# A change to a kernel

A Trainium2 kernel in raw Bass. Each change is traced through the code before it is run; then its result is given, and at the end why.

## The inputs

From the reference program:

~~~python
kernel_name = 'mk_cond_seq_d2_seqx_r4_04f29e'
~~~

The reference program's inputs, by name, type and shape:

~~~text
x: float32 [8, 512, 256]
itok_B_0_7: int32 [8]
itok_B_34_63: int32 [8]
fside_Bx16xSxS_0: float32 [8, 16, 512, 512]
mask_Bx1xSxS_bk0: bool [8, 1, 512, 512]
L0_cond_Wi: float32 [8, 256, 1024]
L0_cond_bi: float32 [8, 1024]
L0_cond_Wo: float32 [8, 1024, 256]
L0_cond_bo: float32 [8, 256]
L0_cond_gamma: float32 [8, 256]
L0_cond_beta: float32 [8, 256]
L1_cond_W_ada: float32 [256, 512]
L1_cond_b_ada: float32 [512]
L1_cond_Wq: float32 [256, 256]
L1_cond_bq: float32 [256]
L1_cond_Wk: float32 [256, 256]
L1_cond_bk: float32 [256]
L1_cond_Wv: float32 [256, 256]
L1_cond_bv: float32 [256]
L1_cond_Wo: float32 [256, 256]
L1_cond_bo: float32 [256]
L1_cond_W1: float32 [256, 1024]
L1_cond_b1: float32 [1024]
L1_cond_W2: float32 [1024, 256]
L1_cond_b2: float32 [256]
L1_cond_g2: float32 [256]
L1_cond_beta2: float32 [256]
~~~

## The kernel

This version passes the check below. Parts that the changes do not touch are left out, as marked.

~~~python
from contextlib import ExitStack
import concourse.bass as bass
from concourse import mybir
F32 = mybir.dt.float32
F32R = mybir.dt.float32r
BF16 = mybir.dt.bfloat16
I32 = mybir.dt.int32
U8 = mybir.dt.uint8
ALU = mybir.AluOpType
ACT = mybir.ActivationFunctionType
AX = mybir.AxisListType
B, S, D, I, H, HD = 8, 512, 256, 1024, 16, 16
NT = S // 128
NK = D // 128
NM = I // 128
VW = HD + 1
PT = 16 * 3
NEG = -1.0e30
TERMS = [(0, 0), (0, 1), (0, 2), (1, 0), (1, 1), (1, 2), (2, 0), (2, 1)]
NP3 = len(TERMS)
# ... lines 21 to 35 stand in the diff
        self.e, self.passed = e, {}
    def wait_ge(self, sem, n):
        if n > self.passed.get(sem.name, 0):
            self.e.wait_ge(sem, n)
            self.passed[sem.name] = n
def rows(a):
    return a.rearrange("(t p) d -> p t d", p=128)
def kpn(a):
    return a.rearrange("(k p) n -> p k n", p=128)
def bc(a, n):
    return a.unsqueeze(1).broadcast_to([128, n, D])
def advance(steps, n):
    for _ in range(n):
        if next(steps, "end") == "end":
            return
def drain(steps):
    for _ in steps:
        pass
def turned_bank(n):
    return n % 3 if n < MORE else (n - MORE - 1) % 4
def turned_depth(n):
    return 3 if n < MORE else 4
def evac_on_act(n):
    return n < ALONE or n % 5 in ON_ACT
def evacs(n):
# ... lines 61 to 67 left out
def program(nc, x, x_t, itok, tstep, bias, mask, Wi, bi, Wo0, bo0, gam, bet, Wada, bada, Wq, bq, Wk, bk, Wv, bv,
            Wo, bo, W1, b1, W2, b2, g2, be2, ident, freqs, out):
    with ExitStack() as ctx:
        def sem(name):
            return ctx.enter_context(nc.semaphore(name))
        def dram(name, shape, dt):
            return nc.dram_tensor(name, shape, dt, kind="Internal").ap()
        def sbuf(stack, name, shape, dt=F32):
            return stack.enter_context(nc.sbuf_tensor(f"t_{name}", shape, dt))
        def psum(stack, name, shape):
            return stack.enter_context(nc.psum_tensor(name, shape, F32))
        sc_qk = dram("sc_qk", [B, 2, 128, NP3, NK, S], BF16)
        sc_v = dram("sc_v", [B, 128, NT, H * VW], F32)
        sc_x2 = dram("sc_x2", [B, 128, NT, D], F32)
        sc_ss = dram("sc_ss", [B, 2 * D], F32)
        sc_c = dram("sc_c", [B, 128, NT, D], F32)
# ... lines 84 to 86 left out
        d_b = [sem(f"d_b{i}") for i in range(NB)]
        d_q, d_m, d_vb, d_o = ([sem(f"d_{n}{i}") for i in range(2)] for n in ("q", "m", "vb", "o"))
        d_cw, d_rb = sem("d_cw"), sem("d_rb")
# ... lines 90 to 93 left out
        v_idb, v_hTl, v_woh, v_wi0, v_wo0, v_xT0, v_x2Tl, v_r1, v_y1, v_x2, v_qr, v_v, v_wsm, v_bq, v_one, v_ang, v_exr, v_emo, v_ch = (
# ... lines 95 to 97 left out
        p_sc, p_T, p_pv, p_ct = (sem(f"p_{n}") for n in ("sc", "T", "pv", "ct"))
        a_exp, a_ev, a_cv, a_mb, a_cw = (sem(f"a_{n}") for n in ("exp", "ev", "cv", "mb", "cw"))
        v_max, v_ev, v_C, v_na, v_nd, v_vz = (sem(f"v_{n}") for n in ("max", "ev", "C", "na", "nd", "vz"))
        g_M, g_n, g_cw = (sem(f"g_{n}") for n in ("M", "n", "cw"))
        p_cT, p_prj, p_lT, p_up, p_dn = (sem(f"p_{n}") for n in ("cT", "prj", "lT", "up", "dn"))
        a_cTh, a_lTh, a_gel2, a_fTh = (sem(f"a_{n}") for n in ("cTh", "lTh", "gel2", "fTh"))
        v_cTl, v_lTl, v_x3, v_hl, v_fTl, v_os = (sem(f"v_{n}") for n in ("cTl", "lTl", "x3", "hl", "fTl", "os"))
# ... lines 105 to 110 left out
        with ExitStack() as st:
# ... lines 112 to 114 left out
            wi_f, wo_f = sbuf(st, "wi_f", [128, NK, I]), sbuf(st, "wo_f", [128, NM, D])
            wi_s = [sbuf(st, f"wi{n}", [128, NK, I], F32R) for n in "hl"]
            xt = sbuf(st, "xt", [128, NK, S])
            xT = [sbuf(st, f"xT{n}", [128, NK, S], F32R) for n in "hl"]
            wo_s = [sbuf(st, f"wo{n}", [128, NM, D], F32R) for n in "hl"]
            hT = [sbuf(st, f"hT{n}", [128, NM, S], F32R) for n in "hl"]
            xs = [sbuf(st, f"x{i}", [128, NT, D]) for i in range(2)]
            itk = sbuf(st, "itk", [1, B], I32)
            tsb = sbuf(st, "tsb", [128, B], I32)
            frq = sbuf(st, "frq", [128, 1])
            em = sbuf(st, "em", [128, 8, 2 * B])
            bis = [sbuf(st, f"bi{i}", [128, NM]) for i in range(2)]
            ob = [sbuf(st, f"ob{i}", [128, 3, D]) for i in range(2)]
            xb = [sbuf(st, f"xb{i}", [128, NT, D]) for i in range(2)]
            r1, y1 = sbuf(st, "r1", [128, NT, D]), sbuf(st, "y1", [128, NT, D])
            x2T = [sbuf(st, f"x2T{n}", [128, NK, S], F32R) for n in "hl"]
            wsm = {n: [sbuf(st, f"w{n}{p}", [128, NK, D], F32R) for p in "hl"] for n in "qkv"}
            stt, mv, rs = sbuf(st, "stt", [128, NT, 6]), [sbuf(st, f"mv{i}", [128, NT, 2]) for i in range(2)], [sbuf(st, f"rs{i}", [128, NT]) for i in range(2)]
            bqk = sbuf(st, "bqk", [128, 2, NK])
            bvb = sbuf(st, "bvb", [128, D])
            ss = sbuf(st, "ss", [128, B, 2 * D])
            x2 = [sbuf(st, f"x2{i}", [128, NT, D]) for i in range(2)]
            v17 = sbuf(st, "v17", [128, NT, H, VW])
            qf, qr = ([sbuf(st, f"{n}{i}", [128, NK, S]) for i in range(2)] for n in ("qf", "qr"))
            parts = [sbuf(st, f"parts{i}", [128, 3, NK, S], BF16) for i in range(2)]
            wstage = {"q": y1, "k": r1, "v": xb[1]}
            wad, bad, emo = qf[0], qr[0][0:B, 0, :], qr[0][0:B, 1, :]
        with ExitStack() as st:
            psS = [psum(st, f"psS{i}", [128, 512]) for i in range(3)]
            psT = [psum(st, f"psT{i}", [128, NT, 128]) for i in range(3)]
            psV = psum(st, "psV", [128, 512])
            psT.append(psum(st, "psT3", [128, NT, 128]))
# ... lines 147 to 153 stand in the diff
            pt = [sbuf(st, f"pt{i}", [128, NT, S]) for i in range(EARLY)]
# ... lines 155 to 171 stand in the diff
            psH2 = [psum(st, f"psH2{i}", [128, 512]) for i in range(2)]
            psO2 = psum(st, "psO2", [128, NT, D])
            ccs, cxs = [sbuf(st, "cin1", [128, NT, D])], [sbuf(st, "rin1", [128, NT, D])]
# ... lines 175 to 197 stand in the diff
                e.dma_start(dst, src).then_inc(signal, 16)
            load(d_id, idf[:, :], ident)
            load(d_it, itk[:, :], itok.rearrange("(a b) -> a b", a=1))
            load(d_xt, xt[:, :, :], kpn(x_t[0]))
            load(d_c, tsb[:, :], tstep.rearrange("(a b) -> a b", a=1).broadcast_to([128, B]))
            load(d_c, frq[:, :], freqs)
            P.wait_ge(d_it, 16)
            expert = {0: e.value_load(itk[0:1, 0:1], min_val=0, max_val=7)}
            def ix(b):
                return bass.ds(expert[b], 1)
            def load_bi(b):
                load(d_bi[b % 2], bis[b % 2][:, :], bi[ix(b), :, :].rearrange("e p m -> (e p) m"))
            def load_small(b):
                for n, a in enumerate((bo0, gam, bet)):
                    load(d_s[b % 2], ob[b % 2][:, n, :], a[ix(b), :].broadcast_to([128, D]))
            def load_x(b):
                load(d_x[b % 2], xs[b % 2][:, :, :], rows(x[b]))
            for i in range(4):
                sl = slice(i * I // 4, (i + 1) * I // 4)
                load(d_wi0[i], wi_f[:, :, sl], Wi[ix(0), :, sl].rearrange("e (k p) i -> p (e k) i", p=128))
            load_bi(0)
            load(d_wo, wo_f[:, :, :], Wo0[ix(0), :, :].rearrange("e (m p) n -> p (e m) n", p=128))
            load_x(0)
            load_small(0)
            P.wait_ge(d_c, 32)
            load(d_w, wad[:, :, :], kpn(Wada))
            load(d_w, bad, bada.rearrange("(a n) -> a n", a=1).broadcast_to([B, 2 * D]))
            load(d_w, bqk[:, 0, :], bq)
            load(d_w, bqk[:, 1, :], bk)
            load(d_w, bvb[:, :], bv.rearrange("(a n) -> a n", a=1).broadcast_to([128, D]))
            load(d_w, wstage["q"][:, 0:NK, :], kpn(Wq))
            load(d_w, wstage["k"][:, 0:NK, :], kpn(Wk))
            load(d_w, wstage["v"][:, 0:NK, :], kpn(Wv))
# ... lines 231 to 235 left out
            def next_xt(b):
                if b < B:
# ... lines 238 to 240 left out
                    load(d_xt, xt[:, :, :], kpn(x_t[b]))
            def next_wi(b):
                if b < B:
                    P.wait_ge(v_wi0, 2)
                    P.wait_ge(g_wil, b + 1)
                    load(d_wi, wi_f[:, :, :], Wi[ix(b), :, :].rearrange("e (k p) i -> p (e k) i", p=128))
            def next_wo(b):
                if b < B:
                    P.wait_ge(v_wo0, 2)
                    P.wait_ge(g_wol, b + 1)
                    load(d_wo, wo_f[:, :, :], Wo0[ix(b), :, :].rearrange("e (m p) n -> p (e m) n", p=128))
# ... lines 252 to 264 left out
            def store_parts(b, n):
# ... lines 266 to 268 left out
                for a in range(3):
                    g = slice(3 * a, min(3 * a + 3, NP3))
                    k = g.stop - g.start
                    load(d_p[n], dst[:, g, :], src[:, 0:k, :] if n else src[:, a:a + 1, :].broadcast_to([128, k, NK * S]))
            def store_v(b):
                P.wait_ge(v_one, 1)
                P.wait_ge(v_v, 4 * (b + 1))
                load(d_v, sc_v[b], v17[:, :, :, :].rearrange("p t h v -> p t (h v)"))
            def store_x2(b):
                P.wait_ge(v_x2, b + 1)
                load(d_x2[b % 2], sc_x2[b], x2[b % 2][:, :, :])
            next_xt(1)
            next_wi(1)
            next_wo(1)
            next_x(2)
            next_bi(2)
            next_xt(2)
            next_wi(2)
            P.wait_ge(v_emo, 1)
            load(d_ss, sc_ss[:, :], emo)
            P.wait_ge(d_ss, 16)
            load(d_ssb, ss[:, :, :], sc_ss.unsqueeze(0).broadcast_to([128, B, 2 * D]))
            def load_bias(u):
                if u >= NB:
                    P.wait_ge(p_T, 4 * (u - NB) + 4)
                load(d_b[u % NB], bt[u % NB][:, :, :], bias[u // H, u % H])
            def load_qk(n):
                b, half = divmod(n, 2)
                P.wait_ge(p_sc, 32 * (n - 1))
                if b < 2 or n < 4:
                    for w in range(2):
                        P.wait_ge(d_p[w], PT * (b + 1))
# ... lines 301 to 309 stand in the diff
                load(d_vb[b % 2], vs[b % 2][:, :, :, :].rearrange("p t h v -> p t (h v)"), sc_v[b])
            def first_attention_loads():
                P.wait_ge(g_wil, B + 1)
                load_bias(0)
                P.wait_ge(g_wol, B + 1)
                load_bias(1)
                P.wait_ge(p_hid, NM * B)
                load_mask(0)
                load_qk(0)
                load_v(0)
            for i in range(1, B):
                next_wo(i + 1)
                next_x(i + 2)
                next_bi(i + 2)
                next_small(i + 1)
                next_xt(i + 2)
                next_wi(i + 2)
                if i == B - 1:
                    first_attention_loads()
                if i >= 2:
                    store_parts(i - 2, 0)
                    store_parts(i - 2, 1)
                    store_v(i - 2)
                store_x2(i - 1)
            def first_stage_over():
                P.wait_ge(v_v, 4 * B)
                P.wait_ge(g_p2, 2 * B)
                P.wait_ge(v_x2Tl, NK * B)
            def attention_loads(n):
                nonlocal nextb
                while nextb < min(UNITS, n // NT + NB) and n >= 4 * (nextb - NB) + 3 + LAG + 1:
                    load_bias(nextb)
                    nextb += 1
                if n == 44:
                    store_parts(B - 1, 0)
                    store_parts(B - 1, 1)
                if n == 48:
                    first_stage_over()
                    P.wait_ge(d_p[0], PT * B)
                    P.wait_ge(d_p[1], PT * B)
                    P.wait_ge(d_v, 16 * B)
# ... lines 351 to 360 stand in the diff
                    load(d_rb, b1c[:, :], b1)
                if n < N and n % 32 == (4 if n > 32 else FIRST) and n // 32 + 1 < 2 * B:
                    if n // 32 == 0:
                        first_stage_over()
                    load_qk(n // 32 + 1)
                if n < N and n % 64 == (22 if n < 64 else 12) and n // 64 + 1 < B:
# ... lines 367 to 381 stand in the diff
            def load_x2(b):
                load(d_r[b % 2], cxs[b % 2][:, :, :], sc_x2[b])
            P.wait_ge(p_down, NT * B)
            for u in range(2, NB):
                load_bias(u)
            nextb, at = NB, 0
            while at < FIRST_TILES:
                attention_loads(at)
                at += 1
            steps = iter(MIX)
            for step in range(15):
                if step == 4:
                    store_parts(B - 2, 0)
                    store_parts(B - 2, 1)
                if step == 6:
                    store_v(B - 2)
                if step == 7:
                    store_x2(B - 1)
                if step == 14:
                    store_v(B - 1)
                for _ in range(MIX[step]):
                    attention_loads(at)
                    at += 1
            while at <= N + LAG - 1:
                attention_loads(at)
                at += 1
            P.wait_ge(p_T, N)
            load_ctx(1)
            load_x2(1)
            while at < N + 40:
# ... lines 412 to 418 left out
            for b in range(B):
                if b:
                    P.wait_ge(v_os, b)
                    load(d_out[(b - 1) % 2], rows(out[b - 1]), os_[(b - 1) % 2][:, :, :])
# ... lines 423 to 428 left out
            for i in range(2):
                hs = slice(2 * i, 2 * i + 2)
                P.wait_ge(v_os, B + i)
                load(d_out[(B - 1) % 2], rows(out[B - 1])[:, hs, :], os_[(B - 1) % 2][:, hs, :])
            P.wait_ge(d_out[0], 16 * B // 2)
            P.wait_ge(d_out[1], 16 * (B // 2 + 1))
        def tensor_program(e):
# ... lines 436 to 445 left out
            def hidden(b, m):
# ... lines 447 to 455 left out
                mm3(psH[m % NH][:, :], [([w[:, kk, ms] for w in wi_s], [z[:, kk, :] for z in xT]) for kk in range(NK)], p_hid)
            def down(b, t):
# ... lines 458 to 464 left out
                mm3(psO[:, t, :], [([z[:, m, ts] for z in hT], [w[:, m, :] for w in wo_s]) for m in range(NM)], p_down,
                    each=[(v_hTl, 8 * b + m + 1) for m in range(NM)])
            def turn_x2(b):
# ... lines 468 to 470 left out
                for kk in range(NK):
# ... lines 472 to 475 left out
            def qkv(b):
                for n, w in enumerate("qk"):
                    for mt in range(NK):
                        ms = slice(mt * 128, (mt + 1) * 128)
                        P.wait_ge(v_wsm, n + 1)
                        P.wait_ge(v_x2Tl, NK * (b + 1))
                        if n:
                            P.wait_ge(a_qf, 4 * b + mt + 1)
                        mm3(psQ[mt][:, :], [([u[:, kk, ms] for u in wsm[w]], [z[:, kk, :] for z in x2T]) for kk in range(NK)], p_q)
                        yield
                for half in range(2):
                    for t in (2 * half, 2 * half + 1):
# ... lines 488 to 490 left out
                        mm3(psQ[half][:, (t % 2) * D:(t % 2 + 1) * D],
                            [([z[:, kk, ts] for z in x2T], [u[:, kk, :] for u in wsm["v"]]) for kk in range(NK)], p_v)
# ... lines 493 to 499 left out
            def first_stage():
                for i in range(B):
                    for m in range(NM):
# ... lines 503 to 511 left out
            def first_stage_end():
                for _ in qkv(B - 2):
# ... lines 514 to 517 left out
                for _ in qkv(B - 1):
                    yield
                yield
            def scores(n):
                u, t = divmod(n, NT)
                b, h = divmod(u, H)
                g = u // 8
                s = psS[n % NS][:, :]
                P.wait_ge(v_max, n - NS + 1)
                if not on_pool(u):
                    P.wait_ge(a_mb, NT * (b + 1))
                    P.wait_ge(v_idb, 1)
                    e.matmul(s, idb[:, :], mb[b % 2][:, t, :], start=True, stop=False)
                P.wait_ge(d_q[g % 2], 32 * (g // 2 + 1))
                e.matmul(s, qs[g % 2][:, h % 8, t * 128:(t + 1) * 128], ks[g % 2][:, h % 8, :], start=on_pool(u), stop=True).then_inc(p_sc, 1)
            def turn_p(n):
# ... lines 534 to 540 left out
                for kk in range(NT):
                    ins = e.transpose(psT[turned_bank(n)][:, kk, :], bt[u % NB][:, t, kk * 128:(kk + 1) * 128], idf[:, :])
                ins.then_inc(p_T, 1)
            def context(gi, kk):
# ... lines 545 to 551 left out
                for g in range(4):
                    u = 4 * gi + g
                    ins = e.matmul(psV[32 * g:32 * g + VW, :], vs[b % 2][:, kk, u % H, :], pt[u % NP][:, kk, :], start=kk == 0, stop=kk == NT - 1)
# ... lines 555 to 561 left out
            def attention(n):
                if n == 19:
                    P.wait_ge(v_v, NT * B)
                if n < N:
                    scores(n)
                if 0 <= n - LAG < N:
                    turn_p(n - LAG)
                for kk in range(NT):
                    m = n - LAG - CLAG - PSTEP * kk
                    if 0 <= m < N and m % 16 == 15:
                        context(m // 16, kk)
                m = n - LAG - CLAG - 2 - 3 * PSTEP
                if 0 <= m < N and m % 16 == 15:
                    turn_c_out(m // 16)
            def turn(src, signal):
                for kk in range(NK):
# ... lines 578 to 585 left out
            def turn_l(b):
# ... lines 587 to 589 left out
                turn(hl[b % 2], p_lT)
            def project(b, t):
                ts = slice(t * 128, (t + 1) * 128)
                P.wait_ge(v_cTl, b + 1)
                P.wait_ge(g_cw, 1)
                P.wait_ge(v_x3, b)
                mm3(psA2[:, t, :], [([z[:, kk, ts] for z in (lT if b == 1 else cT)], [u[:, kk, :] for u in wl["o"]]) for kk in range(NK)], p_prj)
            def up(b, m):
                ms = slice(m * 128, (m + 1) * 128)
                P.wait_ge(g_cw, 5)
                P.wait_ge(v_lTl, b + 1)
                P.wait_ge(a_gel2, 8 * b + m - 1)
                mm3(psH2[m % 2][:, :], [([w[:, kk, ms] for w in wl["1"]], [z[:, kk, :] for z in lT]) for kk in range(NK)], p_up)
            def down2(b, t):
                ts = slice(t * 128, (t + 1) * 128)
                P.wait_ge(g_cw, 9)
                P.wait_ge(v_os, b)
                mm3(psO2[:, t, :], [([z[:, m, ts] for z in fT], [w[:, m, :] for w in wl["2"]]) for m in range(NM)], p_dn,
                    each=[(v_fTl, 8 * b + m + 1) for m in range(NM)])
# ... lines 609 to 616 left out
            for k in MIX:
                advance(tail, 1)
                for _ in range(k):
                    attention(at)
                    at += 1
            while at <= N + LAG - 1:
                attention(at)
                at += 1
            P.wait_ge(v_max, N)
            turn_c(0)
            while at <= N + LAG + CLAG + 3 * PSTEP - 1:
                attention(at)
                at += 1
            P.wait_ge(a_ev, evacs(N - 1)[0])
            P.wait_ge(v_ev, evacs(N - 1)[1])
# ... lines 632 to 634 left out
            while at < N + 40:
# ... lines 636 to 641 left out
            for b in range(B):
                for m in range(NM):
# ... lines 644 to 654 left out
        def scalar_program(e):
            P = Port(e)
            def copy(dst, src, signal):
                e.activation(dst, src, ACT.Copy).then_inc(signal, 1)
            def split_xt(b):
                P.wait_ge(d_xt, 16 * (b + 1))
                P.wait_ge(p_hid, 8 * b)
                for h in range(1):
                    copy(xT[0][:, :, :], xt[:, :, :], a_xTh)
            def split_wi(b):
                if b == 0:
                    for i in range(4):
                        sl = slice(i * I // 4, (i + 1) * I // 4)
                        P.wait_ge(d_wi0[i], 16)
                        copy(wi_s[0][:, :, sl], wi_f[:, :, sl], a_wih)
                else:
                    P.wait_ge(d_wi, 16 * b)
                    P.wait_ge(p_hid, 8 * b)
                    copy(wi_s[0][:, :, :], wi_f[:, :, :], a_wih)
            def split_wo0():
                P.wait_ge(d_wo, 16)
                for i in range(4):
                    sl = slice(i * D // 4, (i + 1) * D // 4)
                    copy(wo_s[0][:, :, sl], wo_f[:, :, sl], a_woh)
            def split_small():
                P.wait_ge(d_w, 128)
                for n in "qkv":
                    copy(wsm[n][0][:, :, :], wstage[n][:, 0:NK, :], a_wsm)
            def hidden(b, m):
# ... lines 684 to 690 left out
                copy(hT[0][:, m, :], f[:, :], a_hTh)
            def turn_x2(b):
                for kk in range(NK):
                    P.wait_ge(p_x2T, NK * b + kk + 1)
                    P.wait_ge(p_v, 4 * b)
                    copy(x2T[0][:, kk, :], psQ[kk][:, :], a_x2Th)
            def low(b, n):
                P.wait_ge(v_qr, 2 * b + n + 1)
                P.wait_ge(g_p2, 2 * b + n - 1)
                copy(parts[n][:, 1, :, :], qr[n][:, :, :], a_p1)
            def qkv(b):
                for n, scale in enumerate((0.25, 1.0)):
                    for mt in range(NK):
# ... lines 704 to 707 left out
                        e.activation(qf[n][:, mt, :], psQ[mt][:, :], ACT.Identity, bias=bqk[:, n, mt:mt + 1], scale=scale).then_inc(a_qf, 1)
# ... lines 709 to 711 left out
                    copy(parts[n][:, 0, :, :], qf[n][:, :, :], a_p0)
                    if n:
                        low(b, 0)
                for half in range(2):
                    if half == 0:
                        low(b, 1)
                    yield
            def embedding():
# ... lines 720 to 723 left out
                e.activation(ex, sn, ACT.Exp, scale=-1.0).then_inc(a_sin, 1)
                P.wait_ge(a_sin, 2)
                e.activation(em[:, 7, :], sn, ACT.Gelu)
            def first_stage():
                split_xt(0)
                split_wi(0)
                for i in range(B):
                    for m in range(NM):
# ... lines 732 to 745 left out
            def first_stage_end():
                for _ in qkv(B - 2):
                    yield
                yield
                turn_x2(B - 1)
                yield
                for _ in qkv(B - 1):
                    yield
                yield
            def exps(n):
                p = bt[n // NT % NB][:, n % NT, :]
                P.wait_ge(v_max, n + 1)
                e.activation(p, p, ACT.Exp, bias=nm[:, n % 16:n % 16 + 1], scale=-1.0).then_inc(a_exp, 1)
            def evac(n):
                u, t = divmod(n, NT)
                P.wait_ge(p_T, n + 1)
                if u >= NP:
                    P.wait_ge(p_pv, (u - NP) // 4 + 1)
                elif u >= EARLY:
                    P.wait_ge(v_v, NT * B)
                    P.wait_ge(g_p2, 2 * B)
                copy(pt[u % NP][:, :, t * 128:(t + 1) * 128], psT[turned_bank(n)][:, :, :], a_ev)
            def context_out(gi):
                P.wait_ge(p_pv, gi + 1)
                P.wait_ge(p_ct, gi)
                copy(cv[:, :], psV[:, :], a_cv)
            def read_mask(b, t):
                P.wait_ge(d_m[b % 2], 16 * (b // 2 + 1))
# ... lines 774 to 784 stand in the diff
                if n < N and n // 64 + 1 < B and n % 4 == 1 and 33 <= n % 64 < 49:
                    read_mask(n // 64 + 1, n % 64 // 4 - 8)
                if 0 <= n - LAG < N and evac_on_act(n - LAG):
                    evac(n - LAG)
                if 0 <= n - XLAG < N:
                    exps(n - XLAG)
                m = n - LAG - CLAG - PSTEP * (NT - 1)
                if 0 <= m < N and m % 16 == 15:
                    context_out(m // 16)
            def turn_c(b):
                P.wait_ge(p_cT, b + 1)
                if b != 1:
                    P.wait_ge(p_prj, NT * b)
                copy((lT if b == 1 else cT)[0][:, :, :], psX2[:, :, :], a_cTh)
            def turn_l(b):
                P.wait_ge(p_lT, b + 1)
                P.wait_ge(p_up, 8 * b)
                P.wait_ge(p_prj, 2 * NT)
                copy(lT[0][:, :, :], psX2[:, :, :], a_lTh)
            def up(b, m):
                f = chf[m % 3]
                k = 8 * b + m
                P.wait_ge(p_up, k + 1)
                P.wait_ge(d_rb, 80)
                P.wait_ge(v_fTl, k // 8 * 8 + m - 2 if m >= 3 else (k - 2 if b else 0))
# ... lines 810 to 812 left out
                copy(fT[0][:, m, :], f[:, :], a_fTh)
# ... lines 814 to 822 left out
            for k in MIX:
                advance(tail, 1)
                for _ in range(k):
                    attention(at)
                    at += 1
            while at <= N + LAG - 1:
# ... lines 829 to 831 left out
            while at <= N + LAG + CLAG + 3 * PSTEP - 1:
# ... lines 833 to 837 left out
            while at < N + 40:
# ... lines 839 to 841 left out
            for b in range(B):
                for m in range(NM):
# ... lines 844 to 848 left out
        def vector_program(e):
            P = Port(e)
            chained = 0
            def chain(ins):
                nonlocal chained
                chained += 1
                ins.then_inc(v_ch, 1)
                return chained
            def low(dst, src, high, signal):
                e.tensor_tensor(dst, src, high.bitcast(F32), ALU.subtract).then_inc(signal, 1)
            def layernorm(src, dst, st, mv, rs, scale, shift, source, ready, varied, rooted, signal):
                P.wait_ge(*source)
                for t in range(NT):
                    k = chain(e.bn_stats(st[:, t, :], src[:, t, :]))
                    yield
                P.wait_ge(v_ch, k)
                for t in range(NT):
                    ins = e.bn_aggr(mv[:, t, :], st[:, t, :])
                    if t < NT - 1:
                        chain(ins)
# ... lines 869 to 872 left out
                for t in range(NT):
                    k = chain(e.scalar_tensor_tensor(out=dst[:, t, :], in0=src[:, t, :], scalar=mv[:, t, 0:1], in1=scale, op0=ALU.subtract, op1=ALU.mult))
                    yield
                P.wait_ge(*rooted)
                P.wait_ge(v_ch, k)
                for t in range(NT):
                    ins = e.scalar_tensor_tensor(out=dst[:, t, :], in0=dst[:, t, :], scalar=rs[:, t:t + 1], in1=shift, op0=ALU.mult, op1=ALU.add)
                    if t < NT - 1:
                        chain(ins)
# ... lines 882 to 884 left out
            def embedding():
                e_, n_, r_, w_ = (em[:, i, 0:B] for i in range(4))
                sc_ = [em[:, 4, 0:B], em[:, 4, B:2 * B]]
                def step(ins):
                    P.wait_ge(v_ch, chain(ins))
                P.wait_ge(d_c, 32)
                step(e.tensor_copy(w_, tsb[:, :]))
                step(e.tensor_scalar(e_, w_, 0.01, None, ALU.mult))
                step(e.tensor_scalar(n_, e_, 4097.0, None, ALU.mult))
# ... lines 894 to 897 left out
                step(e.scalar_tensor_tensor(out=w_, in0=n_, scalar=-100.0, in1=w_, op0=ALU.mult, op1=ALU.add))
                yield
                step(e.scalar_tensor_tensor(out=w_, in0=r_, scalar=-100.0, in1=w_, op0=ALU.mult, op1=ALU.add))
                step(e.scalar_tensor_tensor(out=e_, in0=w_, scalar=0.01, in1=e_, op0=ALU.mult, op1=ALU.add))
                step(e.tensor_scalar(e_, e_, 4000.0, None, ALU.mult))
                step(e.tensor_scalar(e_, e_, frq[:, 0:1], None, ALU.mult))
                yield
                for c in range(2):
                    step(e.tensor_scalar(n_, e_, 0.15915494309189535, 0.25 * c, ALU.mult, ALU.add))
# ... lines 907 to 909 left out
                    step(e.scalar_tensor_tensor(out=r_, in0=n_, scalar=-6.28125, in1=e_, op0=ALU.mult, op1=ALU.add))
                    step(e.scalar_tensor_tensor(out=r_, in0=n_, scalar=-0.0019350051879882812, in1=r_, op0=ALU.mult, op1=ALU.add))
                    step(e.scalar_tensor_tensor(out=r_, in0=n_, scalar=-3.0199159819e-07, in1=r_, op0=ALU.mult, op1=ALU.add))
# ... lines 913 to 917 left out
                bad1 = chain(e.tensor_scalar(bad[:, 0:D], bad[:, 0:D], 1.0, None, ALU.add))
# ... lines 919 to 922 left out
                step(e.reciprocal(ex, ex))
                e.tensor_tensor(ex, ex, sn, ALU.mult).then_inc(v_exr, 1)
                yield
                P.wait_ge(p_emb, 1)
                P.wait_ge(v_ch, bad1)
                e.tensor_tensor(emo, psQ[0][0:B, :], bad, ALU.add).then_inc(v_emo, 1)
            def split_small():
                P.wait_ge(d_w, 128)
                e.tensor_scalar(bqk[:, 0, :], bqk[:, 0, :], 0.25, None, ALU.mult).then_inc(v_bq, 1)
                for i, n in enumerate("qkv"):
                    P.wait_ge(a_wsm, i + 1)
                    low(wsm[n][1][:, :, :], wstage[n][:, 0:NK, :], wsm[n][0][:, :, :], v_wsm)
            def hidden(b, m):
                P.wait_ge(a_hTh, 8 * b + m + 1)
                low(hT[1][:, m, :], psH[m % NH][:, :], hT[0][:, m, :], v_hTl)
            def turn_x2(b):
                for kk in range(NK):
                    P.wait_ge(a_x2Th, NK * b + kk + 1)
                    low(x2T[1][:, kk, :], psQ[kk][:, :], x2T[0][:, kk, :], v_x2Tl)
            def split_wo(b):
                if b == 0:
                    for i in (0, 2):
                        sl = slice(i * D // 4, (i + 1) * D // 4)
                        P.wait_ge(a_woh, i + 1)
                        low(wo_s[1][:, :, sl], wo_f[:, :, sl], wo_s[0][:, :, sl], v_wo0)
# ... lines 948 to 951 left out
            def norms(b):
# ... lines 953 to 960 left out
                def ready2():
                    P.wait_ge(p_x2T, NK * (b - 1))
# ... lines 963 to 971 left out
            def qkv(b):
# ... lines 973 to 976 left out
                for half in range(2):
                    for t in (2 * half, 2 * half + 1):
# ... lines 979 to 981 left out
                        e.tensor_tensor(v17[:, t, :, 0:HD], psQ[half][:, (t % 2) * D:(t % 2 + 1) * D].rearrange("p (h d) -> p h d", d=HD),
                                        bvb[:, :].rearrange("p (h d) -> p h d", d=HD), ALU.add).then_inc(v_v, 1)
                    yield
            def first_stage():
                P.wait_ge(a_xTh, 1)
                low(xT[1][:, :, :], xt[:, :, :], xT[0][:, :, :], v_xT0)
                for i in (0, 2):
                    sl = slice(i * I // 4, (i + 1) * I // 4)
                    P.wait_ge(a_wih, i + 1)
                    low(wi_s[1][:, :, sl], wi_f[:, :, sl], wi_s[0][:, :, sl], v_wi0)
                e.memset(v17[:, :, :, HD:VW], 1.0).then_inc(v_one, 1)
                for i in range(B):
                    side = norms(i - 1) if i else embedding()
                    advance(side, 1 if i else 0)
                    for m in range(NM):
# ... lines 997 to 1025 left out
            def read_any(b):
                P.wait_ge(v_max, 64 * b + NT)
                P.wait_ge(v_nd, b - 1)
                e.tensor_scalar(na[b % 2][:, :], nm[:, 0:NT], -0.5 * NEG, None, ALU.is_lt).then_inc(v_na, 1)
            def scores(n):
                u, t = divmod(n, NT)
                s = psS[n % NS][:, :]
                P.wait_ge(p_sc, n + 1)
                P.wait_ge(d_b[u % NB], 16 * (u // NB + 1))
                if on_pool(u):
                    P.wait_ge(g_M, masks(u, t // 2))
                P.wait_ge(a_exp, n - 15)
                if n % 64 >= 16 and n % 16 < NT:
                    P.wait_ge(v_na, n // 64 + 1)
                e.tensor_tensor_reduce(bt[u % NB][:, t, :], s, bt[u % NB][:, t, :], -1.0, 3.0e38, ALU.add, ALU.min, nm[:, n % 16:n % 16 + 1]).then_inc(v_max, 1)
            def evac(n):
                u, t = divmod(n, NT)
                P.wait_ge(p_T, n + 1)
                if u >= NP:
                    P.wait_ge(p_pv, (u - NP) // 4 + 1)
                elif u >= EARLY:
                    P.wait_ge(v_v, NT * B)
                    P.wait_ge(g_p2, 2 * B)
                e.tensor_copy(pt[u % NP][:, :, t * 128:(t + 1) * 128], psT[turned_bank(n)][:, :, :]).then_inc(v_ev, 1)
            def context_out(gi):
                b, hg = divmod(gi, 4)
                P.wait_ge(p_ct, gi + 1)
                P.wait_ge(g_n, b)
                e.tensor_copy(cr[:, :, 4 * hg:4 * hg + 4, :], psC[:, :, :, 0:VW]).then_inc(v_C, 1)
                if hg == 3:
# ... lines 1056 to 1064 stand in the diff
                    P.wait_ge(a_qf, 4 * B)
                    e.memset(psV[:, :], 0.0).then_inc(v_vz, 1)
                if n < N and n % 64 == 7:
                    read_any(n // 64)
                if n < N:
                    scores(n)
                if 0 <= n - LAG < N and not evac_on_act(n - LAG):
                    evac(n - LAG)
                m = n - LAG - CLAG - 2 - 3 * PSTEP
                if 0 <= m < N and m % 16 == 15:
                    context_out(m // 16)
            def turn_c(b):
                P.wait_ge(a_cTh, b + 1)
                dst = lT if b == 1 else cT
                low(dst[1][:, :, :], psX2[:, :, :], dst[0][:, :, :], v_cTl)
            def turn_l(b):
                P.wait_ge(a_lTh, b + 1)
                low(lT[1][:, :, :], psX2[:, :, :], lT[0][:, :, :], v_lTl)
            def residual(b):
                P.wait_ge(g_xbo, b + 1)
                P.wait_ge(p_prj, NT * (b + 1))
                P.wait_ge(v_os, b - 1)
                e.tensor_tensor(x3[b % 2][:, :, :], psA2[:, :, :], cxs[b % 2][:, :, :], ALU.add).then_inc(v_x3, 1)
            def norms2(b):
                def ready():
                    P.wait_ge(p_lT, b - 1)
                    P.wait_ge(d_rb, 80)
                yield from layernorm(x3[b % 2], hl[b % 2], cstt, cmv, crs, rb[:, 1, :], rb[:, 2, :], (v_x3, b + 1), ready, (v_var3, b + 1), (g_rs3, b + 1), v_hl)
            def up(b, m):
                P.wait_ge(a_fTh, 8 * b + m + 1)
                low(fT[1][:, m, :], chf[m % 3][:, :], fT[0][:, m, :], v_fTl)
            def store(b):
# ... lines 1097 to 1099 left out
                e.tensor_tensor(os_[b % 2][:, :, :], psO2[:, :, :], x3[b % 2][:, :, :], ALU.add).then_inc(v_os, 1)
            def store_last():
                b = B - 1
                for i in range(2):
# ... lines 1104 to 1107 left out
                    e.tensor_tensor(os_[b % 2][:, hs, :], psO2[:, hs, :], x3[b % 2][:, hs, :], ALU.add).then_inc(v_os, 1)
# ... lines 1109 to 1120 left out
            for k in MIX:
                advance(tail, 1)
                for _ in range(k):
# ... lines 1124 to 1126 left out
            while at <= N + LAG - 1:
# ... lines 1128 to 1130 left out
            while at <= N + LAG + CLAG + 3 * PSTEP - 1:
# ... lines 1132 to 1137 left out
            while at < N + 40:
                attention(at)
                at += 1
            for b in range(B):
# ... lines 1142 to 1147 left out
                for m in range(NM):
# ... lines 1149 to 1160 left out
        def gpsimd_program(e):
            P = Port(e)
            rooted = 1
            def low(dst, src, high, signal):
                e.tensor_tensor(dst, src, high.bitcast(F32), ALU.subtract).then_inc(signal, 1)
# ... lines 1166 to 1172 left out
            def split_wo(b):
                if b == 0:
                    for i in (1, 3):
                        sl = slice(i * D // 4, (i + 1) * D // 4)
                        P.wait_ge(a_woh, i + 1)
                        low(wo_s[1][:, :, sl], wo_f[:, :, sl], wo_s[0][:, :, sl], g_wol)
                else:
                    P.wait_ge(v_woh, b)
                    P.wait_ge(p_down, NT * b)
                    low(wo_s[1][:, :, :], wo_f[:, :, :], wo_s[0][:, :, :], g_wol)
# ... lines 1183 to 1189 left out
            def split_xt(b):
                P.wait_ge(a_xTh, b + 1)
                P.wait_ge(p_hid, 8 * b)
                low(xT[1][:, :, :], xt[:, :, :], xT[0][:, :, :], g_xTl)
            def split_wi(b):
                P.wait_ge(a_wih, 4 + b)
                P.wait_ge(p_hid, 8 * b)
                low(wi_s[1][:, :, :], wi_f[:, :, :], wi_s[0][:, :, :], g_wil)
# ... lines 1198 to 1201 left out
                    e.tensor_tensor(parts[n][:, 2, :, :], qr[n][:, :, :], parts[n][:, 1, :, :], ALU.subtract).then_inc(g_p2, 1)
            def first_stage():
                for i in (1, 3):
                    sl = slice(i * I // 4, (i + 1) * I // 4)
                    P.wait_ge(a_wih, i + 1)
                    low(wi_s[1][:, :, sl], wi_f[:, :, sl], wi_s[0][:, :, sl], g_wil)
                for i in range(B):
                    split_wo(i)
                    add_bo(i)
                    if i:
                        root(rs[0], mv[0], 1e-12, (v_var1, i), g_rs1)
                    if i + 1 < B:
                        split_xt(i + 1)
                        split_wi(i + 1)
                    if i:
                        root(rs[1], mv[1], 1e-5, (v_var2, i), g_rs2)
                    if i >= 2:
                        third(i - 2)
            def add_mask(u):
                b = u // H
                P.wait_ge(d_b[u % NB], 16 * (u // NB + 1))
                P.wait_ge(a_mb, NT * (b + 1))
                for i in range(2):
                    hs = slice(2 * i, 2 * i + 2)
                    e.tensor_tensor(bt[u % NB][:, hs, :], bt[u % NB][:, hs, :], mb[b % 2][:, hs, :], ALU.add).then_inc(g_M, 1)
# ... lines 1227 to 1238 stand in the diff
                    if on_pool(nextm):
                        add_mask(nextm)
                    nextm += 1
                if n in split_w_at:
                    split_w(*split_w_at[n])
                m = n - LAG - CLAG - 2 - 3 * PSTEP
                if 0 <= m < N and m % 64 == 63:
                    divide(m // 64)
            def add_bo2(b):
                P.wait_ge(d_r[b % 2], 16 * (b // 2 + 1))
                P.wait_ge(d_rb, 80)
                e.tensor_tensor(cxs[b % 2][:, :, :], cxs[b % 2][:, :, :], bc(rb[:, 0, :], NT), ALU.add).then_inc(g_xbo, 1)
            def add_b2(b):
                P.wait_ge(v_hl, b + 1)
                e.tensor_tensor(x3[b % 2][:, :, :], x3[b % 2][:, :, :], bc(rb[:, 3, :], NT), ALU.add).then_inc(g_x3b, 1)
            e.memset(half[:, :], -0.5).then_inc(g_pw, 1)
            first_stage()
            nextm, at = 0, 0
            root(rs[0], mv[0], 1e-12, (v_var1, B), g_rs1)
            root(rs[1], mv[1], 1e-5, (v_var2, B), g_rs2)
            for b in (B - 2, B - 1):
                if b == B - 2:
                    while at < 4:
                        attention(at)
# ... lines 1263 to 1268 left out
            while at <= N + LAG - 1:
# ... lines 1270 to 1272 left out
            while at <= N + LAG + CLAG + 3 * PSTEP - 1:
# ... lines 1274 to 1278 left out
            while at < N + 40:
# ... lines 1280 to 1289 left out
        def _(e):
            sync_program(e)
        @block.tensor
        def _(e):
            tensor_program(e)
        @block.scalar
        def _(e):
            scalar_program(e)
        @block.vector
        def _(e):
            vector_program(e)
        @block.gpsimd
        def _(e):
# ... lines 1303 to 1309 left out
def kernel(**inputs):
# ... lines 1311 to 1315 left out
    def give(name, a):
        arrays[name] = a
        args.append(nc.dram_tensor(name, a.shape, mybir.dt.from_np(a.dtype), kind="ExternalInput").ap())
    for name in _INS:
        a = np.ascontiguousarray(inputs[name])
        if name.startswith("mask"):
            a = np.ascontiguousarray(a.reshape(B, NT, 128, S).transpose(0, 2, 1, 3))
        if name.startswith("fside"):
            a = np.ascontiguousarray(a.reshape(B, H, NT, 128, S).transpose(0, 1, 3, 2, 4))
# ... lines 1325 to 1329 left out
    args.insert(1, nc.dram_tensor("in_x_t", a.shape, F32, kind="ExternalInput").ap())
# ... lines 1331 to 1333 left out
    args.append(nc.dram_tensor("out_0", (B, S, D), F32, kind="ExternalOutput").ap())
# ... lines 1335 to 1337 left out
~~~

## The check

Each version is built for the chip and then run in the instruction-level simulator with its race detector on. The run must end, and the outputs must be finite and agree with the reference within bounds. A version can fail by a data race, a semaphore race, a deadlock, NaN or inf, wrong values, a read of memory that it has not written, or a refusal by the build. The simulator fills memory that was never written with NaN and refuses most reads of bytes that still belong to an earlier tile. The race detector takes semaphore waits and drains, with what follows from them, as order. Queue order serves between TensorE's matmuls and transposes, except in the row-tile case below; on another engine it does not order a compute instruction's write after an earlier compute instruction's read, whatever the distance. It also counts as data races, when nothing orders them, two engines on one PSUM bank and 32-partition quadrant, reads included; two matmuls from different row tiles of one tiling mode into one bank and quadrant; and two Pool instructions in which different Q7 cores both read or both write the same 16 partitions, the cores being counted from each operand's start partition. A wait on an engine's compute instruction covers its earlier compute instructions. Most reads of SBUF or PSUM bytes last written under another tensor's name are refused, padding included.

## Change 1, to the kernel above

~~~diff
--- before.py
+++ after.py
@@ -21,15 +21,14 @@
 KR = HD * NP3
 UNITS = B * H
 N = UNITS * NT
-NB, NP, NS, EARLY, MORE = 5, 6, 3, 5, 21
+NB, NP, NS, EARLY, MORE = 5, 8, 3, 5, 21
 NH = 4
-LAG, XLAG, PSTEP, CLAG, SLAG, FIRST = 4, 1, 2, 2, 12, 20
+LAG, XLAG, PSTEP, CLAG, SLAG, FIRST = 4, 1, 4, 2, 6, 20
 ON_ACT = (0, 2, 4)
 ALONE, BY_PE = 25, 6
 FIRST_TILES = 3
 MIX = [0, 1, 1, 1, 1, 1, 2, 2, 1, 1, 1, 1, 1, 1, 0]
 SIDE_A, SIDE_C = (1, 3), (1, 2, 3)
-CLEAR = 28000
 PI = 3.1415925
 class Port:
     def __init__(self, e):
@@ -147,7 +146,7 @@
             psC = psV.rearrange("p (t g d) -> p t g d", t=NT, g=4)
             bt = [sbuf(st, f"bt{i}", [128, NT, S]) for i in range(2)]
             qs, ks = [sbuf(st, "qs0", [KR, 8, S], BF16)], [sbuf(st, "ks0", [KR, 8, S], BF16)]
-            mk, mb = [sbuf(st, "mk0", [128, NT, S], U8)], [sbuf(st, "mb0", [128, NT, S], BF16)]
+            mk, mb = sbuf(st, "mk", [128, NT, S], U8), [sbuf(st, "mb0", [128, NT, S], BF16)]
             vs = [sbuf(st, "vs0", [128, NT, H, VW])]
             bt += [sbuf(st, f"bt{i}", [128, NT, S]) for i in range(2, NB)]
             nm = sbuf(st, "nm", [128, 16])
@@ -155,17 +154,16 @@
             pt += [sbuf(st, f"pt{i}", [128, NT, S]) for i in range(EARLY, NP)]
             qs.append(sbuf(st, "qs1", [KR, 8, S], BF16))
             ks.append(sbuf(st, "ks1", [KR, 8, S], BF16))
-            mk.append(sbuf(st, "mk1", [128, NT, S], U8))
             mb.append(sbuf(st, "mb1", [128, NT, S], BF16))
             vs.append(sbuf(st, "vs1", [128, NT, H, VW]))
-            den = sbuf(st, "den", [128, NT, H])
             cv = sbuf(st, "cv", [128, 512])
             cr = sbuf(st, "cr", [128, NT, H, VW])
-            cx = [sbuf(st, f"cx{i}", [128, NT, D]) for i in range(2)]
+            den = cr[:, :, :, HD]
+            cx = sbuf(st, "cx", [128, NT, D])
             ws = {"o": (Wo, NK, D), "1": (W1, NK, I), "2": (W2, NM, D)}
             wl = {n: [sbuf(st, f"cw{n}{p}", [128, k, w], F32R) for p in "hl"] for n, (_, k, w) in ws.items()}
             rb, b1c = sbuf(st, "rb", [128, 4, D]), sbuf(st, "b1c", [128, NM])
-            wf = sbuf(st, "wf", [128, NK * I])
+            wf = sbuf(st, "wf", [128, 512])
         with ExitStack() as st:
             psX2 = psum(st, "psX2", [128, NK, 512])
             psA2 = psum(st, "psA2", [128, NT, D])
@@ -175,23 +173,23 @@
             cT = [sbuf(st, f"cT{n}", [128, NK, S], F32R) for n in "hl"]
             lT = [sbuf(st, f"lT{n}", [128, NK, S], F32R) for n in "hl"]
             chf = [sbuf(st, f"chf{i}", [128, S]) for i in range(3)]
-            fT = [sbuf(st, f"chT{n}", [128, NM, S], F32R) for n in "hl"]
+            fT = [sbuf(st, "chTh", [128, NM, S], F32R)]
             x3 = [sbuf(st, f"x3{i}", [128, NT, D]) for i in range(2)]
-            hl = [sbuf(st, f"hl{i}", [128, NT, D]) for i in range(2)]
+            os_ = [sbuf(st, "os0", [128, NT, D])]
             warm = sbuf(st, "warm", [128, NM])
             cstt, cmv, crs = sbuf(st, "cstt", [128, NT, 6]), sbuf(st, "cmv", [128, NT, 2]), sbuf(st, "crs", [128, NT])
-            os_ = [sbuf(st, f"os{i}", [128, NT, D]) for i in range(2)]
-            sbuf(st, "clear", [128, CLEAR])
+            sbuf(st, "clear", [128, 16])
             ccs.insert(0, sbuf(st, "cin0", [128, NT, D]))
             cxs.insert(0, sbuf(st, "rin0", [128, NT, D]))
+            fT.append(sbuf(st, "chTl", [128, NM, S], F32R))
+            hl = [sbuf(st, f"hl{i}", [128, NT, D]) for i in range(2)]
+            os_.append(sbuf(st, "os1", [128, NT, D]))
         w_chunks, load_w_at, split_w_at, at = {}, {}, {}, 100
         for w, (_, k, wd) in ws.items():
             w_chunks[w] = len(split_w_at)
-            load_w_at[at] = w
             for c in range(k * wd // 512):
+                load_w_at[at] = split_w_at[at + 9] = (w, c)
                 at += 10
-                split_w_at[at] = (w, c)
-            at += 16
         def sync_program(e):
             P = Port(e)
             def load(signal, dst, src):
@@ -301,9 +299,8 @@
                 for dst, w in ((qs, 0), (ks, 1)):
                     load(d_q[n % 2], dst[n % 2][:, :, :], sc_qk[b, w, :, :, half, :].rearrange("(h d) i s -> (d i) h s", d=HD))
             def load_mask(b):
-                if b > 1:
-                    P.wait_ge(a_mb, NT * (b - 1))
-                load(d_m[b % 2], mk[b % 2][:, :, :], mask[b])
+                P.wait_ge(a_mb, NT * b)
+                load(d_m[b % 2], mk[:, :, :], mask[b])
             def load_v(b):
                 P.wait_ge(d_v, 16 * (b + 1))
                 P.wait_ge(p_pv, 4 * (b - 1))
@@ -351,10 +348,13 @@
                     P.wait_ge(d_x2[0], 16 * B // 2)
                     P.wait_ge(d_x2[1], 16 * B // 2)
                 if n in load_w_at:
-                    w = load_w_at[n]
-                    a, k, wd = ws[w]
-                    P.wait_ge(g_cw, w_chunks[w])
-                    load(d_cw, wf[:, 0:k * wd].rearrange("p (k n) -> p k n", n=wd), kpn(a))
+                    w, c = load_w_at[n]
+                    a, _, wd = ws[w]
+                    P.wait_ge(g_cw, w_chunks[w] + c)
+                    if wd > 512:
+                        load(d_cw, wf[:, :], kpn(a)[:, c * 512 // wd, c * 512 % wd:c * 512 % wd + 512])
+                    else:
+                        load(d_cw, wf[:, :].rearrange("p (k n) -> p k n", n=wd), kpn(a)[:, c * 512 // wd:(c + 1) * 512 // wd, :])
                 if n == 68:
                     for i, a in enumerate((bo, g2, be2, b2)):
                         load(d_rb, rb[:, i, :], a.rearrange("(a n) -> a n", a=1).broadcast_to([128, D]))
@@ -367,15 +367,15 @@
                     load_mask(n // 64 + 1)
                 if n < N and n % 64 == 28 and n // 64 + 1 < B:
                     load_v(n // 64 + 1)
-                if n == 3 * N // 4:
-                    P.wait_ge(g_cw, 9)
+                if n == N - 7:
+                    P.wait_ge(p_T, N - 12)
                     load_ctx(0)
                     load_x2(0)
                 m = n - LAG - CLAG - 2 - 3 * PSTEP - SLAG
                 if 0 <= m < N and m % 64 == 63:
                     b = m // 64
                     P.wait_ge(g_n, b + 1)
-                    load(d_o[b % 2], sc_c[b], cx[b % 2][:, :, :])
+                    load(d_o[b % 2], sc_c[b], cx[:, :, :])
             def load_ctx(b):
                 P.wait_ge(d_o[b % 2], 16 * (b // 2 + 1))
                 load(d_l[b % 2], ccs[b % 2][:, :, :], sc_c[b])
@@ -774,11 +774,11 @@
                 if b > 1:
                     P.wait_ge(p_sc, 64 * (b - 1))
                     P.wait_ge(g_M, masks(16 * (b - 1) - 2, 1))
-                e.activation(mb[b % 2][:, t, :], mk[b % 2][:, t, :], ACT.Copy, scale=NEG).then_inc(a_mb, 1)
+                e.activation(mb[b % 2][:, t, :], mk[:, t, :], ACT.Copy, scale=NEG).then_inc(a_mb, 1)
             def split_w(w, c):
                 cs = slice(c * 512, (c + 1) * 512)
-                P.wait_ge(d_cw, 16 * ("o12".index(w) + 1))
-                copy(wl[w][0].rearrange("p k n -> p (k n)")[:, cs], wf[:, cs], a_cw)
+                P.wait_ge(d_cw, 16 * (w_chunks[w] + c + 1))
+                copy(wl[w][0].rearrange("p k n -> p (k n)")[:, cs], wf[:, :], a_cw)
             def attention(n):
                 if n in split_w_at:
                     split_w(*split_w_at[n])
@@ -1056,9 +1056,9 @@
                     nb = na[b % 2][:, :].unsqueeze(2).broadcast_to([128, NT, H])
                     P.wait_ge(v_C, gi + 1)
                     P.wait_ge(v_na, b + 1)
-                    P.wait_ge(v_ch, chain(e.tensor_tensor(den[:, :, :], cr[:, :, :, HD], nb, ALU.mult)))
-                    P.wait_ge(v_ch, chain(e.reciprocal(den[:, :, :], den[:, :, :])))
-                    e.tensor_tensor(den[:, :, :], den[:, :, :], nb, ALU.mult).then_inc(v_nd, 1)
+                    P.wait_ge(v_ch, chain(e.tensor_tensor(den, cr[:, :, :, HD], nb, ALU.mult)))
+                    P.wait_ge(v_ch, chain(e.reciprocal(den, den)))
+                    e.tensor_tensor(den, den, nb, ALU.mult).then_inc(v_nd, 1)
             def attention(n):
                 if n == 19:
                     P.wait_ge(v_v, NT * B)
@@ -1227,12 +1227,12 @@
             def split_w(w, c):
                 cs = slice(c * 512, (c + 1) * 512)
                 P.wait_ge(a_cw, w_chunks[w] + c + 1)
-                low(wl[w][1].rearrange("p k n -> p (k n)")[:, cs], wf[:, cs], wl[w][0].rearrange("p k n -> p (k n)")[:, cs], g_cw)
+                low(wl[w][1].rearrange("p k n -> p (k n)")[:, cs], wf[:, :], wl[w][0].rearrange("p k n -> p (k n)")[:, cs], g_cw)
             def divide(b):
                 P.wait_ge(v_nd, b + 1)
-                P.wait_ge(d_o[b % 2], 16 * (b // 2))
-                e.tensor_tensor(cx[b % 2][:, :, :].rearrange("p t (h d) -> p t h d", d=HD), cr[:, :, :, 0:HD],
-                                den[:, :, :].unsqueeze(3).broadcast_to([128, NT, H, HD]), ALU.mult).then_inc(g_n, 1)
+                P.wait_ge(d_o[(b - 1) % 2], 16 * ((b + 1) // 2))
+                e.tensor_tensor(cx[:, :, :].rearrange("p t (h d) -> p t h d", d=HD), cr[:, :, :, 0:HD],
+                                den.unsqueeze(3).broadcast_to([128, NT, H, HD]), ALU.mult).then_inc(g_n, 1)
             def attention(n):
                 nonlocal nextm
                 while nextm < min(UNITS, n // NT + 3) and (nextm < H or n >= 64 * (nextm // H) - 15):
~~~

### Trace

1. The hunks in order:
- Constants: NP 6→8, PSTEP 2→4, SLAG 12→6, CLEAR gone.
- `mk`: one U8 buffer at the same offset as `mk0`.
- Second-stage SBUF: pt6 and pt7 added, mk1 and `den` gone (`den` becomes column HD of `cr`), one `cx`, `wf` 8192→2048 bytes.
- Third-stage SBUF: fTl, hl and os1 move behind cin0/rin0; `clear` is 16 words.
- Weight schedule: one 512-column chunk per load.
- `load_mask`, chunked `load`, ctx load at N-7, one-buffer `cx` store.
- Scalar `mk` and `wf` reads; vector in-place `den`; gpsimd `wf` read and `divide`.

2. pt ring. `context(gi, 3)` is issued at step 16gi+15+6+12 = 16gi+33. Slot reuse first occurs for unit 4gi+8, whose first evac is at 16gi+36 and waits `p_pv` ≥ (u-8)//4+1 = gi+1. That is behind step 33 in every queue, so no cycle forms. Units 5, 6 and 7 take the `elif u >= EARLY` waits. Context of group gi+1 starts at 16gi+37, after `turn_c_out` and `context_out` at 16gi+35. The ring closes.

3. Weight chunks. Loads are at 100, 110, … 180 and splits at 109, … 189; `w_chunks` is o:0, 1:1, 2:5. Load j waits `g_cw` ≥ j. Scalar waits `d_cw` ≥ 16(j+1), and gpsimd waits `a_cw` ≥ j+1 before reading `wf`. Chunk 0: no wait, 16, 1. Chunk 4: 4, 80, 5. Chunk 8: 8, 144, 9. Only one DMA is in flight on `d_cw`. For wd=1024, c=3: row 1, columns 512 to 1023, the same flat range as `cs`. For wd=256, c=3: rows 6 and 7. Project, up and down2 wait 1, 5 and 9, which match. Closed.

4. Mask. `load_mask(1)` at step 22 waits `a_mb` ≥ 4. `load_mask(2)` at step 76 waits 8, reached by scalar at step 45. The eighth waits 28. Every read of the old mask precedes the overwrite. Closed.

5. `cx` and `den`. `divide(0)` waits for nothing, `divide(1)` for `d_o[0]` ≥ 16, `divide(7)` for `d_o[0]` ≥ 64, which is the fourth even store (batch 6). Sync stores batch b at 64b+89 and divide(b+1) comes at 64b+147, so no cycle. The in-place `den` chain waits `v_ch` between instructions, and `divide` waits `v_nd`. The next `cr` write waits `g_n` ≥ b, which covers both parts of `cr`. Operands are SBUF fp32. Closed.

6. Third-stage addresses, from the common base: cin1, rin1 to 8192; cT 16384; lT 24576; chf 30720; fTh 47104; x3 55296; os0 59392; warm, cstt, cmv and crs (padded to 32 bytes) 59584; clear 59648; cin0, rin0 to 67840. In the second stage bt2 starts at 43264, so bt4 is 59648 to 67840, an exact match. The early load waits `p_T` ≥ 500, and unit 124 (slot 4) ends at tile 499. Closed. fTl, hl and os1 lie on nm, last read by `exps(511)` at step 512, and on pt0 to pt3, last read by group 30 at step 513, before the project matmuls issued after the tail starts. `ccs[1]` waits `p_T` ≥ N. Closed from the printed lines; uses of `warm` are left out.

7. Space. The second stage ends as follows: pt7 133440, qs1/ks1 149824, mb1 153920, vs1 158272, cv 160320, cr 164672, cx 168768, wl 205632, rb 209728, b1c 209760, wf 211808. About 208 KiB (212992) is usable, as the Trainium skill's SBUF page has it. That leaves about 1,200 bytes for the common tensors. The declarations of idf, idb, half and na are left out; a 128-wide fp32 and bf16 identity takes 768. It plausibly fits.

8. The shift of 16384 bytes for pt6/pt7, less mk1 (2048) and den (256), moves `cr` from 146240..150592 to 160320..164672. Does it meet a first-stage buffer still in use? First stage: wi_f through hT end at 94208, xs 102400, small ones (itk 32, tsb 32, frq padded 32, em 512, bis 64) 103072, ob 109216, xb 117408, r1/y1 125600, x2T 133792, wsm 146080, stt/mv/rs 146304, bqk/bvb 147360, ss 163744, x2[0] 167840, x2[1] 171936. The three lines before `wi_f` are left out; they stand where PSUM would be declared. So `cr` runs 928 bytes into x2[0]. Without padding x2[0] would start at 163668 and still overlap.

9. Who last uses x2[0]? Batch 6: vector writes it, tensor turns it, and `load(d_x2[b % 2], sc_x2[b], x2[b % 2]...)` has a DMA read it, issued by `store_x2(i - 1)` at i=7. Its completion brings `d_x2[0]` to 64. The printed wait for it is `P.wait_ge(d_x2[0], 16 * B // 2)` at sync step 48. `first_stage_over` at step 20 waits only `v_v`, `g_p2` and `v_x2Tl`, not `d_x2[0]`. Batch 7 writes x2[1], so a buffer-reuse wait there concerns `d_x2[1]`; lines 953 to 960 and 963 to 971 are left out.

10. When is `cr` first written there? `context_out(0)` on vector is at step 15+20 = 35 and waits `p_ct` ≥ 1 and `g_n` ≥ 0. It writes heads 0 to 3 of every t. For t=3 that is 160320+3264 = 163584 to 163856, meeting x2[0] in 112 bytes. `context_out(1)` at step 51 writes 163856 to 164128, wholly inside.

11. Does anything carry sync step 48 to vector step 35 or 51? Bias u is loaded at sync step 4u-12. Step 35 uses unit 8 (load at 20) and step 51 uses unit 12 (load at 36). The other early loads are qk(1) at 20, mask at 22, v(1) at 28 and qk(2) at 36. All precede 48. Bias 16, loaded at 52, first reaches vector at step 64, so heads 8 to 11 at step 67 are ordered but the first two groups are not. Later DMAs from the same queue give no order either: the Trainium skill's DMA page leaves the completion semaphore as the ordering. In the old layout `cr` ended at 150592, inside ss, whose readers were finished.

12. The other early buffers from pt5 on: pt5 to pt7 lie on ob, xb, r1, y1 and x2T; qs1/ks1 on x2T's end, wsm, stt, mv, rs, bqk, bvb and ss; mb1, vs1 and cv on ss. Their compute readers end under `first_stage_over`, the evac waits or vector's own progress. `cx` at step 83 and the weights from 109 come after the step-48 waits carried by bias loads.

13. Weighing: ring, chunks, mask, division and third-stage overlay all close. The open fault is the batch 6 x2 store reading bytes that vector's `cr` write at step 35 overwrites, with no printed wait between. It is an order fault on every schedule, though the data would normally have left long before, so values would not reveal it. Space is the smaller risk. The forecast is a data race in SBUF.

Verdict before the run: it fails with a data race (chance of passing: 24 in 100).

### Result

The version passed the check. It also gave the right result on a Trainium2 chip.

## Why change 1 passed

A near version failed with a data race:

~~~text
RaceCondition: Single-core race (core 0)
WRITE(t_rin0) without proper synchronization with prior op READ(t_nm) which is Activation instruction #1118, but this WRITE is only synchronized with Activation instructions through #1116. The current op is SDMA packets on HWDGE queue of SP (qSPDynamicHW) engines 0,1,2,3,4,5,6,7,8,9,10,11,12,13,14,15 (#343 on engine 0).
Prior Instruction I-11588 : ACT Activation wait:S[v_max]>=501 out=[dt.float32@t_bt0_set:[[2048, 128], [1, 512]]] in=[dt.float32@t_bt0_set:[[2048, 128], [1, 512]], dt.float32@t_nm_set+4:[[16, 128], [1, 1]], -1, 0] func=ActivationFunctionType.Exp  update:S[a_exp]++1
[cut]
~~~

From that version to this one:

~~~diff
--- before.py
+++ after.py
@@ -179,5 +179,5 @@
             warm = sbuf(st, "warm", [128, NM])
             cstt, cmv, crs = sbuf(st, "cstt", [128, NT, 6]), sbuf(st, "cmv", [128, NT, 2]), sbuf(st, "crs", [128, NT])
-            sbuf(st, "clear", [128, 20])
+            sbuf(st, "clear", [128, 16])
             ccs.insert(0, sbuf(st, "cin0", [128, NT, D]))
             cxs.insert(0, sbuf(st, "rin0", [128, NT, D]))
~~~

The tightest place is the overlay of the third stage on the second. From the common base, `bt2` starts at 43264, so `bt4` occupies 59648 to 67840 and `nm` starts at 67840. In the third stage, with small tensors padded to 32 bytes, `clear` of 16 words ends at 59648. `cin0` and `rin0` then cover exactly `bt4`.

Their loads come after `P.wait_ge(p_T, N - 12)`, that is 500. Unit 124 is the last in slot 4 and ends at tile 499, so that wait frees `bt4`, but it does not free `nm`, which the later `exps` still read.

With `[128, 20]` the tensor takes 96 bytes and `rin0` ends at 67872, over the first eight floats of `nm`. The message names `t_rin0` against a read of `t_nm_set+4`, by the instruction that waits `v_max` at 501. That is `exps(500)`, which uses column 4 and which `p_T` at 500 does not cover. The message decides this pair. The 32-byte padding is likely, because an overlap of only 16 bytes would miss column 4.

`cr` over `x2[0]` also holds. After `store_x2(6)`, `for u in range(2, NB)` issues bias loads on the same queue. Vector waits for `d_b` of unit 2 before tile 8, well before `context_out(0)` at step 35. The Trainium skill's DMA page says that an earlier descriptor has finished reading when a later one completes.

The trace in hindsight. Step 11 went wrong: "Later DMAs from the same queue give no order either". It treated a store that only reads SBUF like one whose write is awaited.

The DMA page, on two DMAs through one engine, denies order for the earlier write but grants it for the earlier read. The hazard was a write after a read: `x2[0]` is the source of the store. Both that store and the bias loads have 128 partitions outermost, so by the page's rule each uses all 16 engines.

`load_bias(2)` is issued after the loop that ends with `store_x2(i - 1)`, and `P.wait_ge(d_b[u % NB], 16 * (u // NB + 1))` holds vector at step 8. The step looked only for a load issued after sync step 48, which was the wrong requirement. Step 13's "on every schedule" fell with it.

Step 8's 928-byte overlap recounts correctly. Step 6 found the exact `bt4` match but did not say that `nm` begins where `rin0` ends, still being read at that time.

To carry over. When a buffer moves onto the source of an earlier DMA, look for a waited later DMA on the same queue and the same engines. It covers the earlier read. When an overlay is packed to the byte, check the next tensor's last reader against the load's wait.
